# A change to a kernel

A Trainium2 kernel in raw Bass. Each change is traced through the code before it is run; then its result is given, and at the end why.

## The inputs

From the reference program:

~~~python
kernel_name = 'mk_gnn_ffn_d1_gnn_r8_5dc0b3'
~~~

The reference program's inputs, by name, type and shape:

~~~text
x: float32 [6250, 512]
src: int32 [106250]
dst: int32 [106250]
L0_gnn_Wh: float32 [4, 512, 128]
L0_gnn_att_src: float32 [4, 128]
L0_gnn_att_dst: float32 [4, 128]
L0_gnn_bias_h: float32 [4, 128]
L0_gnn_W_out: float32 [512, 512]
L0_gnn_b_out: float32 [512]
L0_gnn_gamma: float32 [512]
L0_gnn_beta: float32 [512]
L0_ffn_Wr_sp: float32 [512, 8]
L0_ffn_br_sp: float32 [8]
L0_ffn_Wr_fq: float32 [512, 8]
L0_ffn_br_fq: float32 [8]
L0_ffn_Ws1: float32 [512, 256]
L0_ffn_bs1: float32 [256]
L0_ffn_Ws2: float32 [256, 512]
L0_ffn_bs2: float32 [512]
L0_ffn_W1_sp: float32 [8, 512, 256]
L0_ffn_b1_sp: float32 [8, 256]
L0_ffn_W2_sp: float32 [8, 256, 512]
L0_ffn_b2_sp: float32 [8, 512]
L0_ffn_W1_fq: float32 [8, 512, 256]
L0_ffn_b1_fq: float32 [8, 256]
L0_ffn_W2_fq: float32 [8, 256, 512]
L0_ffn_b2_fq: float32 [8, 512]
~~~

## The kernel

This version passes the check below. Parts that the changes do not touch are left out, as marked.

~~~python
from contextlib import ExitStack
import concourse.bass as bass
from concourse import mybir
F32 = mybir.dt.float32
BF16 = mybir.dt.bfloat16
I32 = mybir.dt.int32
ALU = mybir.AluOpType
ACT = mybir.ActivationFunctionType
AX_X = mybir.AxisListType.X
P = 128
N = 6250
D = 512
KD = D // P
# ... lines 14 to 16 left out
NT = (N + P - 1) // P
NP = NT * P
LAST = N - (NT - 1) * P
GE = 256
NG = (E + GE - 1) // GE
PAD = NG * GE - E
U = NG + NT - 1
CP = 116
NC = U // CP
TU = 2 * U
SLOPE = 0.2
EPS = 1e-5
BIG = 1.0e30
FF = 256
# ... lines 31 to 37 stand in the diff
        ctx.enter_context(nc.allow_non_contiguous_dma(reason="small columns and index rows"))
        def dram(name, shape, dt=F32):
            if scratch == "Internal":
                return nc.dram_tensor(name, shape, dt).ap()
            return nc.dram_tensor("dbg_" + name, shape, dt, kind=scratch).ap()
        held = []
        def sem(name):
            held.append(nc.alloc_semaphore(name))
            return held[-1]
        def phase(run, *args):
            run(*args)
            nc.clear_and_free_semaphores(list(held))
            held.clear()
            nc.all_engine_barrier()
        def sems(name, n):
            return [sem(f"{name}{i}") for i in range(n)]
        def reused(eng, semaphore, value, n):
            if not isinstance(n, int) or n:
                eng.wait_ge(semaphore, value)
        def pipeline(eng, slots, total, stages, loops=()):
            rounds = total // slots
            def step(n, s, more=()):
                for lag, fn in (*stages, *more):
                    if s >= lag:
                        fn(n, s - lag)
                    elif not isinstance(n, int) or n:
                        fn(n - 1, s - lag + slots)
            for n in range(2):
                for s in range(slots):
                    step(n, s)
            first = 2
            for cut, more, at_cut in loops:
                with eng.Fori(first, cut) as i:
                    for s in range(slots):
                        step(i, s, more)
                at_cut()
                first = cut
            if first < rounds:
                with eng.Fori(first, rounds) as i:
                    for s in range(slots):
                        step(i, s)
            for t in range(rounds * slots, total + max(lag for lag, _ in stages)):
                for lag, fn in stages:
                    if t - lag < total:
                        fn((t - lag) // slots, (t - lag) % slots)
        def earlier(eng, semaphores, n, s, back, each=1):
            if s >= back:
                eng.wait_ge(semaphores[s - back], (n + 1) * each)
            elif not isinstance(n, int) or n:
                eng.wait_ge(semaphores[s - back + len(semaphores)], n * each)
        def sb(stack, name, shape, dt=F32):
            return stack.enter_context(nc.sbuf_tensor(name, shape, dt))
# ... lines 90 to 93 left out
        src_d = dram("src_d", [NG, GE], I32)
        dst_d = dram("dst_d", [NG, GE], I32)
        tile_d = dram("tile_d", [U], I32)
# ... lines 97 to 102 left out
        lg = sb(ctx, "lg", [P, NT, 2 * NE])
# ... lines 104 to 106 left out
        srcE = sb(edges, "srcE", [P, TU], I32)
        dlE = sb(edges, "dlE", [P, TU])
        trow = sb(edges, "trow", [1, U + 8], I32)
        hiE = sb(edges, "hiE", [P, TU])
        trow0 = sb(edges, "trow0", [1, U], I32)
        x9E = sb(edges, "x9E", [P, TU, 9])
        def constants():
            cz, ci = sem("cz"), sem("ci")
# ... lines 115 to 123 left out
        def project_nodes():
            S = 4
            with ExitStack() as c:
# ... lines 127 to 139 left out
                w_in, att_in, x_zero, passed = sem("w_in"), sem("att_in"), sem("x_zero"), sem("passedA")
                prod_ready, logits_ready = sems("prod_ready", S), sems("node_logits_ready", S)
                x_in, st_ready, mv_ready, ve_ready = sems("x_in", S), sems("st_ready", S), sems("mv_ready", S), sems("ve_ready", S)
                rstd_ready, xl_ready, xlT_ready, xT_ready = sems("rstd_ready", S), sems("xl_ready", S), sems("xlT_ready", S), sems("xT_ready", S)
                proj_ready, xp_ready, stored = sems("proj_ready", S), sems("xp_ready", S), sems("stored", S)
                def is_last(n, j):
                    return isinstance(n, int) and n * S + j == NT - 1
                with nc.Block() as block:
                    @block.sync
                    def _(sp):
                        def weights(n, j):
                            if isinstance(n, int) and n * S + j == 0:
# ... lines 152 to 155 left out
                        def load(n, j):
                            if is_last(n, j):
                                sp.wait_ge(x_zero, 1)
                                sp.dma_start(xin[0:LAST, j], a["x"][(NT - 1) * P:N, :]).then_inc(x_in[j], 16)
                            else:
                                reused(sp, xl_ready[j], n, n)
                                sp.dma_start(xin[:, j], a["x"][bass.ts(n * S + j, P), :]).then_inc(x_in[j], 16)
                        pipeline(sp, S, NT, [(0, load), (0, weights)])
                    @block.vector
                    def _(dve):
                        def stats(n, j):
                            if is_last(n, j):
# ... lines 168 to 176 left out
                        def normalise(n, j):
                            dve.wait_ge(rstd_ready[j], n + 1)
                            reused(dve, xlT_ready[j], n, n)
                            nc.vector.tensor_scalar(xl[:, j], xin[:, j], mv[:, j, 0:1], rstd[:, j, 0:1],
                                                    ALU.subtract, ALU.mult).then_inc(xl_ready[j], 1)
                        def copy_out(n, j):
                            dve.wait_ge(proj_ready[j], n + 1)
                            reused(dve, stored[j], n * 32, n)
                            reused(dve, prod_ready[j], n * 2, n)
                            nc.vector.tensor_copy(xp[:, j], psX[:, j % 2]).then_inc(xp_ready[j], 1)
                        def node_logits(n, j):
                            dve.wait_ge(prod_ready[j], n * 2 + 2)
                            nc.vector.tensor_reduce(aN[:, bass.ds(n * S + j, 1)].rearrange("p a e -> p (a e)"),
                                                    prod[:, j % 2].rearrange("p s h o -> p (s h) o"), AX_X, ALU.add).then_inc(logits_ready[j], 1)
                        pipeline(dve, S, NT, [(0, stats), (1, normalise), (3, copy_out), (4, node_logits)])
                    @block.gpsimd
                    def _(pool):
# ... lines 194 to 196 left out
                        def multiply(n, j):
                            if isinstance(n, int) and n * S + j == 0:
# ... lines 199 to 201 left out
                            for s in range(2):
                                nc.gpsimd.tensor_tensor(prod[:, j % 2, s].rearrange("p h o -> p (h o)"), xp[:, j],
                                                        att[:, s].rearrange("p h o -> p (h o)"), ALU.mult).then_inc(prod_ready[j], 1)
                        pipeline(pool, S, NT, [(0, deviation), (3, multiply)])
                    @block.tensor
                    def _(pe):
# ... lines 208 to 213 left out
                        def project(n, j):
                            if isinstance(n, int) and n * S + j == 0:
# ... lines 216 to 224 left out
                    def _(act):
# ... lines 226 to 229 left out
                        def store(n, j):
                            row = bass.ts(n * S + j, P)
                            act.wait_ge(xp_ready[j], n + 1)
                            act.dma_start(xp_d[row, :], xp[:, j]).then_inc(stored[j], 16)
                            act.wait_ge(logits_ready[j], n + 1)
                            act.dma_start(as_d[row, :], aN[:, bass.ds(n * S + j, 1), 0:H].rearrange("p a e -> p (a e)")).then_inc(stored[j], 16)
                        pipeline(act, S, NT, [(0, copy_turned), (4, store)])
                        for j in range(S):
                            act.wait_ge(stored[j], ((NT - 1 - j) // S + 1) * 32)
        def plan_units():
            with ExitStack() as c:
# ... lines 241 to 254 left out
                pad_set, edges_in, hi_in, iotas = sem("pad_set"), sem("edges_in"), sem("hi_in"), sem("iotas")
                rows_b, rows_out, lo_steps = sem("rows_b"), sem("rows_outB"), sem("lo_steps")
# ... lines 257 to 259 left out
                b1, key_b, gidx, rows_in, rows_f, tile_out, tile_in = (
                    sem("b1"), sem("key_b"), sem("gidx"), sem("rows_in"), sem("rows_f"), sem("tile_out"), sem("tile_in"))
                with nc.Block() as block:
# ... lines 263 to 300 left out
                    def _(dve):
# ... lines 302 to 320 left out
                        nc.vector.tensor_scalar(tbase[:], tu[:], float(P), None, ALU.mult).then_inc(b1, 1)
# ... lines 322 to 338 left out
        def rows_to_edges(pairs, tag):
            with ExitStack() as c:
                pt = ps(c, "pt" + tag, [P, 2, D])
                turned, copied = sem("turned" + tag), sem("copied" + tag)
# ... lines 343 to 359 left out
        def gather_logits():
            S, CU = 2, 8
            CT, VT = 2 * CU, 10
            CHUNKS = U // CU
            W = NT * H
            with ExitStack() as c:
# ... lines 366 to 377 left out
                ix = sb(c, "ixC", [P, S, CT - VT], I32)
# ... lines 379 to 381 left out
                iotas, prep, table_ready = sem("iotasC"), sem("prepC"), sem("table_ready")
                rows_in, ix_in, onehots = sems("rows_inC", S), sems("ix_inC", S), sems("onehots", S)
                dst_rows_in, dst_onehots, column_ready = sems("dst_rows_in", S), sems("dst_onehots", S), sem("column_ready")
                picked, selected, dst_picked, dst_kept = sems("picked", VT // 2), sems("selected", VT // 2), sems("dst_picked", S), sems("dst_kept", S)
                sel_read, gathered, kept, passed = sem("sel_read"), sems("gathered", S), sems("kept", S), sem("passedC")
                with nc.Block() as block:
                    @block.sync
                    def _(sp):
                        def load(n, s):
# ... lines 391 to 396 left out
                            sp.dma_start(ix[:, s], srcE[:, bass.ds((n * S + s) * CT + VT, CT - VT)]).then_inc(ix_in[s], 16)
                        pipeline(sp, S, CHUNKS, [(0, load)])
                    @block.gpsimd
                    def _(pool):
                        nc.gpsimd.iota(pidx[:], [[0, 1]], base=0, channel_multiplier=1).then_inc(iotas, 1)
                        nc.gpsimd.iota(hidx[:], [[1, NT], [0, H]], base=0, channel_multiplier=0).then_inc(iotas, 1)
                        def gather(n, s):
                            pool.wait_ge(ix_in[s], n * 16 + 16)
# ... lines 405 to 473 left out
                    def _(act):
# ... lines 475 to 485 left out
                        def keep(n, s):
                            act.wait_ge(gathered[s], n * (16 * (CT - VT)) + 16 * (CT - VT))
                            nc.scalar.copy(aE[:, bass.ds((n * S + s) * CT + VT, CT - VT), 0:H], gs[:, s]).then_inc(kept[s], 1)
# ... lines 489 to 491 left out
        def edges_to_rows():
            with ExitStack() as c:
                pt = ps(c, "ptC", [CP, 2, NC, P])
                turned, copied = sem("turnedC"), sem("copiedC")
# ... lines 496 to 512 left out
        def edge_softmax():
            with ExitStack() as c:
# ... lines 515 to 524 left out
                d1, rows_out, rows_back, car_out, car_back = (sem("d1"), sem("rows_out"), sem("rows_back"),
                                                              sem("car_out"), sem("car_back"))
                small_ready, carry_ready, logits_ready, exp_ready = sem("small_ready"), sem("carry_ready"), sem("logits_ready"), sem("exp_ready")
                self_summed = sem("self_summed")
                asv, aself, adst = aR[:, 0:H], aR[:, H:2 * H], aR[:, 2 * H:3 * H]
                with nc.Block() as block:
# ... lines 531 to 535 left out
                    def _(dve):
# ... lines 537 to 592 left out
                        for h in range(H):
                            link(nc.vector.tensor_tensor(fwd[:, h], fwd[:, h], aself[:, h], ALU.max))
                            for part in (asv, aself):
                                nc.vector.tensor_tensor(part[:, h], part[:, h], fwd[:, h], ALU.subtract).then_inc(logits_ready, 1)
# ... lines 597 to 600 left out
                    def _(act):
                        for h in range(H):
                            act.wait_ge(logits_ready, 2 * h + 2)
                            for part in (asv, aself):
                                nc.scalar.activation(part[:, h], part[:, h], ACT.Exp).then_inc(exp_ready, 1)
# ... lines 606 to 627 left out
        def aggregate():
            S, LAG = 8, 3
            UT = 2
            with ExitStack() as c:
                ix = sb(c, "ix", [P, S, UT], I32)
# ... lines 633 to 640 left out
                acc_zero, node_iota, node_row, passed = sem("acc_zero"), sem("node_iota"), sem("node_row"), sem("passedE")
                ix_in, g_in = sems("ix_in", S), sems("g_in", S * UT)
                weights_in, onehot_ready = sems("weights_in", S), sems("onehot_ready", S)
                scaled_act, scaled_dve, summed, added = sems("scaled_act", S), sems("scaled_dve", S), sems("summed", S), sems("added", S)
                def tiles(n, s):
                    return bass.ds(n * (S * UT) + s * UT, UT)
                with nc.Block() as block:
                    @block.sync
                    def _(sp):
                        def indices(n, s):
                            for k in range(UT):
                                reused(sp, g_in[s * UT + k], n * 16, n)
                            sp.dma_start(ix[:, s], srcE[:, tiles(n, s)]).then_inc(ix_in[s], 16)
                        pipeline(sp, S, U, [(0, indices)])
                    @block.gpsimd
                    def _(pool):
                        nc.gpsimd.iota(nodei[:], [[1, P]], base=0, channel_multiplier=0).then_inc(node_iota, 1)
                        def gather(n, s):
                            pool.wait_ge(ix_in[s], n * 16 + 16)
# ... lines 660 to 667 left out
                    def _(dve):
# ... lines 669 to 674 left out
                        ZT = -(-(NT - 1) // (2 * S))
                        def zero(n, s):
                            if isinstance(n, int) and n < 2:
                                first = 1 + (n * S + s) * ZT
                                nc.vector.memset(acc[:, first:min(NT, first + ZT)], 0.0).then_inc(acc_zero, 1)
# ... lines 680 to 689 left out
                        def scale(n, s):
                            for k in range(UT):
                                dve.wait_ge(g_in[s * UT + k], n * 16 + 16)
                                for h in range(2, H):
                                    nc.vector.tensor_scalar(g[:, s, k, h], g[:, s, k, h], x9[:, s, k, h:h + 1], None,
                                                            ALU.mult).then_inc(scaled_dve[s], 1)
# ... lines 696 to 740 left out
        def finish_nodes():
            S = 6
            with ExitStack() as c:
# ... lines 744 to 769 left out
                w_in, wT_turned, wT_ready, sums_ready = sem("w_inF"), sem("wT_turned"), sem("wT_ready"), sem("sums_ready")
                x_in, x_zero, passed = sems("x_inF", S), sem("x_zeroF"), sem("passedF")
                self_added, hh_ready, hT_turned, hT_ready = sems("self_added", S), sems("hh_ready", S), sems("hT_turned", S), sems("hT_ready", S)
                y_summed, y_ready, st_ready, mv_ready = sems("y_summed", S), sems("y_readyF", S), sems("st_readyF", S), sems("mv_readyF", S)
                ve_ready, rstd_ready, norm_steps = sems("ve_readyF", S), sems("rstd_readyF", S), sems("norm_steps", S)
                b_summed, b_ready, b_split, b_in = sem("b_summed"), sem("b_ready"), sem("b_split"), sem("b_in")
                xb_ready, x1_ready, x1b_ready = sems("xb_ready", S), sems("x1_ready", S), sems("x1b_ready", S)
                xl_ready, xl_turned, x2T_ready = sems("xl_readyF", S), sems("xl_turned", S), sems("x2T_ready", S)
                lg_summed, lg_ready, x2T_stored = sems("lg_summed", S), sems("lg_ready", S), sems("x2T_stored", S)
                xl_stored, z_stored = sems("xl_stored", S), sems("z_stored", S)
                LOADS = 8
                def is_last(n, j):
                    return isinstance(n, int) and n * S + j == NT - 1
                with nc.Block() as block:
                    @block.sync
                    def _(sp):
                        sp.dma_start(wo, a["W_out"].rearrange("(k p) i -> p k i", p=P)).then_inc(w_in, 16)
                        for b, bank in enumerate(("sp", "fq")):
                            sp.dma_start(wr[:, :, b * NE:(b + 1) * NE], a["Wr_" + bank].rearrange("(k p) e -> p k e", p=P)).then_inc(w_in, 16)
# ... lines 789 to 793 left out
                        def load(n, j):
# ... lines 795 to 797 left out
                            if is_last(n, j):
                                sp.wait_ge(x_zero, 1)
                                sp.dma_start(xin[0:LAST, j], a["x"][(NT - 1) * P:N, :]).then_inc(x_in[j], 16)
# ... lines 801 to 804 left out
                        def store(n, j):
                            sp.wait_ge(xl_ready[j], n + 1)
                            sp.dma_start(xl_d[bass.ts(n * S + j, P), :], xl[:, j % 3]).then_inc(xl_stored[j], 16)
                            sp.wait_ge(x1b_ready[j], n + 1)
                            sp.dma_start(z_d[bass.ts(n * S + j, P), :], x1b[:, j % 3]).then_inc(z_stored[j], 16)
                        pipeline(sp, S, NT, [(0, load), (S - 1, store)])
                    @block.gpsimd
                    def _(pool):
# ... lines 813 to 820 left out
                        def deviation(which):
                            def fn(n, j):
# ... lines 823 to 826 left out
                                nc.gpsimd.tensor_tensor(rstd[:, j, which, 1:2], ve[:, j, which, 1:2], rstd[:, j, which, 0:1],
                                                        ALU.mult).then_inc(rstd_ready[j], 1)
# ... lines 829 to 835 left out
                    def _(dve):
# ... lines 837 to 841 left out
                        nc.vector.tensor_scalar(rsum[:], accs[:, :, 8:9].to_broadcast([P, NT, H]), -1.0, 1.0, ALU.mult, ALU.add).then_inc(sums_ready, 1)
# ... lines 843 to 877 left out
                        def residual(n, j):
                            dve.wait_ge(y_ready[j], n + 1)
                            nc.vector.tensor_tensor(y[:, j % 2], y[:, j % 2], row["gamma"][:], ALU.mult).then_inc(norm_steps[j], 1)
# ... lines 881 to 930 left out
                    def _(act):
# ... lines 932 to 937 left out
                        def scale_heads(n, j):
                            act.wait_ge(self_added[j], n * 4 + 4)
                            for h in range(H):
                                cols = slice(h * HD, (h + 1) * HD)
                                nc.scalar.activation(xp[:, j, cols], xp[:, j, cols], ACT.Copy, scale=rsum[:, bass.ds(n * S + j, 1), h]).then_inc(hh_ready[j], 1)
# ... lines 943 to 952 left out
                        def copy_rows(n, j):
# ... lines 954 to 958 left out
                            act.dma_start(x2T_d[bass.ts(n * S + j, P), :], x2T[:, j % 2]).then_inc(x2T_stored[j], 16)
                        def copy_logits(n, j):
                            act.wait_ge(lg_summed[j], n + 1)
                            nc.scalar.copy(lg[:, bass.ds(n * S + j, 1)].rearrange("p a e -> p (a e)"), psR[:, 0, 0:2 * NE]).then_inc(lg_ready[j], 1)
                        pipeline(act, S, NT, [(3, normalise_out), (5, copy_rows), (4, normalise_residual), (6, copy_logits),
                                               (0, scale_heads), (0, copy_heads)])
                        for j in range(S):
                            for stored in (xl_stored, z_stored, x2T_stored):
                                act.wait_ge(stored[j], 16 * ((NT - 1 - j) // S + 1))
        def route():
            B2 = 2 * NE
            with ExitStack() as c:
# ... lines 971 to 982 left out
                br_in = sem("br_in")
# ... lines 984 to 1004 left out
                free = rec[:, NE:].rearrange("p e c -> p (e c)")
                xT, z = free[:, 0:S * D].rearrange("p (s d) -> p s d", d=D), free[:, S * D:2 * S * D].rearrange("p (s d) -> p s d", d=D)
                free = free[:, 2 * S * D:]
                ws1, ws2 = free[:, 0:KD * FF].rearrange("p (k f) -> p k f", f=FF), free[:, KD * FF:KD * FF + FF // P * D].rearrange("p (k o) -> p k o", o=D)
                free = free[:, KD * FF + FF // P * D:]
                ys, free = free[:, 0:2 * D].rearrange("p (s d) -> p s d", d=D), free[:, 2 * D:]
# ... lines 1011 to 1013 left out
                ws_in, xT_in, z_in = sem("ws_in"), sems("xT_inG", S), sems("z_inG", S)
                up_summed, hs_ready, down_summed = sems("up_summedG", S), sems("hs_ready", S), sems("down_summedG", S)
                ys_ready, z_ready, z_stored = sems("ys_ready", S), sems("z_ready", S), sems("z_storedG", S)
                staged, scattered = sems("staged", S), sems("scattered", S)
                g1, gz, g2, g3, g4, filled = sem("g1"), sem("gz"), sem("g2"), sem("g3"), sem("g4"), sem("filled")
                e_ready, e_done, perm_in, passed = sem("e_ready"), sem("e_done"), sem("perm_in"), sem("passedG")
# ... lines 1020 to 1022 left out
                def total_on(eng, unit, first):
                    def fn(n, j):
                        if (isinstance(n, int) and n < 2) == first:
                            eng.wait_ge(z_in[j], n * 16 + 16)
# ... lines 1027 to 1029 left out
                with nc.Block() as block:
                    @block.gpsimd
                    def _(pool):
                        nc.gpsimd.iota(iota8[:], [[0, 2], [1, NE]], base=0, channel_multiplier=0).then_inc(gz, 1)
                        nc.gpsimd.iota(prow[:], [[0, 1]], base=0, channel_multiplier=1).then_inc(gz, 1)
                        nc.gpsimd.iota(toki[:], [[P, NT]], base=0, channel_multiplier=1).then_inc(gz, 1)
                        nc.gpsimd.iota(jrow[:], [[1, ET]], base=0, channel_multiplier=0).then_inc(gz, 1)
# ... lines 1037 to 1043 left out
                        def scatter(n, j):
                            pool.wait_ge(staged[j], n * 2 + 2)
                            pool.sem_inc(passed, 1)
                            for b in range(2):
                                pool.indirect_dma_start(perm_d, bass.IndirectOffsetOnAxis(ap=idx[:, j, b:b + 1], axis=0),
                                                        tok[:, j:j + 1], None, bounds_check=2 * ET * P - 1,
                                                        oob_is_err=False).then_inc(scattered[j], 16)
                        pipeline(pool, S, NT, [(0, total_on(pool, nc.gpsimd, True)), (4, scatter)])
                    @block.sync
                    def _(sp):
                        for b, bank in enumerate(("sp", "fq")):
                            sp.dma_start(br[:, b * NE:(b + 1) * NE], a["br_" + bank].partition_broadcast(P)).then_inc(br_in, 16)
# ... lines 1056 to 1060 left out
                        def load(n, j):
                            tile = bass.ts(n * S + j, P)
                            reused(sp, up_summed[j], n, n)
                            sp.dma_start(xT[:, j], x2T_d[tile, :]).then_inc(xT_in[j], 16)
                            reused(sp, z_stored[j], n * 16, n)
                            sp.dma_start(z[:, j], z_d[tile, :]).then_inc(z_in[j], 16)
                        def load_expert(n, j):
                            if j == S - 1:
                                load_weights(sp, "sp", NE - 1 - n if isinstance(n, int) else n - 2)
                        pipeline(sp, S, NT, [(0, load), (0, load_expert)])
# ... lines 1071 to 1075 left out
                    def _(act):
                        act.wait_ge(ws_in, 48)
                        def exp(n, j):
                            if isinstance(n, int) and n * S + j == 1:
                                act.wait_ge(e_ready, 1)
                                nc.scalar.activation(ex[:], ex[:], ACT.Exp).then_inc(e_done, 1)
                        def gelu(n, j):
# ... lines 1083 to 1091 left out
                        def store(n, j):
                            act.wait_ge(z_ready[j], n + 1)
                            act.dma_start(z_d[bass.ts(n * S + j, P), :], z[:, j]).then_inc(z_stored[j], 16)
                        pipeline(act, S, NT, [(0, gelu), (1, copy_down), (0, exp), (3, store)])
# ... lines 1096 to 1098 left out
                    def _(pe):
                        def count(n, j):
                            if not isinstance(n, int) or n * S + j != 3:
# ... lines 1102 to 1123 left out
                        pipeline(pe, S, NT, [(0, count), (0, up), (1, down)])
                    @block.vector
                    def _(dve):
# ... lines 1127 to 1134 left out
                        link(nc.vector.tensor_scalar(real[:], far[:], float(LAST), None, ALU.is_lt))
                        link(nc.vector.tensor_scalar(far[:], real[:], -30000.0, 30000.0, ALU.mult, ALU.add))
# ... lines 1137 to 1140 left out
                        link(nc.vector.tensor_tensor(ohb, lgb, mx[:].unsqueeze(2).to_broadcast([P, 2 * NT, NE]), ALU.subtract))
                        link(nc.vector.tensor_copy(ex[:], oh[:]))
                        nc.vector.memset(slotf[:], 0.0).then_inc(e_ready, 1)
                        link(nc.vector.tensor_scalar(oh[:], oh[:], 0.0, -float(NE), ALU.is_equal, ALU.mult))
                        link(nc.vector.tensor_tensor(oh[:], oh[:], iota8f[:].unsqueeze(1).to_broadcast([P, NT, B2]), ALU.add))
                        link(nc.vector.tensor_reduce(mx[:], ohb, AX_X, ALU.min))
                        link(nc.vector.tensor_tensor(ohb, ohb, mx[:].unsqueeze(2).to_broadcast([P, 2 * NT, NE]), ALU.is_equal))
                        nc.vector.tensor_scalar(oh[:, NT - 1], oh[:, NT - 1], real[:, 0:1], None, ALU.mult).then_inc(g2, 1)
                        dve.wait_ge(e_done, 1)
                        link(nc.vector.tensor_reduce(gate[:], exb, AX_X, ALU.add))
                        link(nc.vector.reciprocal(gate[:], gate[:]))
# ... lines 1152 to 1156 left out
                        for k in range(B2):
                            link(nc.vector.tensor_tensor_scan(pre[:, :, k], ones[:, 0:NT], tot[:, :, k], 0.0, ALU.mult, ALU.add))
# ... lines 1159 to 1164 left out
                        for b in range(2):
                            link(nc.vector.tensor_tensor_scan(ends[:, b], ones[:, 0:NE], nt[:, b * NE:(b + 1) * NE], 0.0, ALU.mult, ALU.add))
                            link(nc.vector.tensor_tensor(base[:, b * NE:(b + 1) * NE], ends[:, b], nt[:, b * NE:(b + 1) * NE], ALU.subtract))
                            link(nc.vector.tensor_scalar(base[:, b * NE:(b + 1) * NE], base[:, b * NE:(b + 1) * NE], float(P), float(b * ET * P),
                                                         ALU.mult, ALU.add))
                        cumb = cum[:].rearrange(banks, b=2)
                        link(nc.vector.tensor_tensor(tot[:], cum[:], oh[:], ALU.mult))
                        link(nc.vector.tensor_reduce(posf[:], tot[:].rearrange(banks, b=2), AX_X, ALU.add))
                        link(nc.vector.tensor_tensor(cum[:], cum[:], base[:].unsqueeze(1).to_broadcast([P, NT, B2]), ALU.add))
                        link(nc.vector.tensor_tensor(cum[:], cum[:], oh[:], ALU.mult))
                        link(nc.vector.tensor_reduce(slotf[:], cumb, AX_X, ALU.add))
                        link(nc.vector.tensor_copy(slot[:].rearrange("p t b -> p (t b)"), slotf[:]))
                        link(nc.vector.tensor_scalar(slotf[:, 2 * NT - 2:2 * NT], slotf[:, 2 * NT - 2:2 * NT], far[:, 0:1], None, ALU.add))
                        link(nc.vector.tensor_copy(sci[:], slotf[:]))
                        link(nc.vector.scalar_tensor_tensor(gate[:], posf[:], float(CAP), gate[:], ALU.is_lt, ALU.mult))
                        link(nc.vector.tensor_copy(jrowf[:], jrow[:]))
                        for b in range(2):
                            link(nc.vector.tensor_tensor(ecmp[:, b], ends[0:1, b].unsqueeze(1).to_broadcast([1, ET, NE]),
                                                         jrowf[:].unsqueeze(2).to_broadcast([1, ET, NE]), ALU.is_le))
                            link(nc.vector.tensor_reduce(ef[:, b], ecmp[:, b], AX_X, ALU.add))
                            link(nc.vector.tensor_scalar(ef[:, b], ef[:, b], float(NE - 1), float(b * NE), ALU.min, ALU.add))
                        link(nc.vector.tensor_copy(erow[0:1, 4:], ef[:].rearrange("a b j -> a (b j)")))
                        def stage(n, j):
                            reused(dve, scattered[j], n * 32, n)
                            nc.vector.tensor_copy(idx[:, j], sci[:, bass.ds((n * S + j) * 2, 2)]).then_inc(staged[j], 1)
                            nc.vector.tensor_copy(tok[:, j:j + 1], toki[:, bass.ds(n * S + j, 1)]).then_inc(staged[j], 1)
                        pipeline(dve, S, NT, [(0, total_on(dve, nc.vector, False)), (0, stage)])
        def experts():
            S = 4
            UP, DOWN = 1, 3
            with ExitStack() as c:
                ix = sb(c, "ixH", [P, S], I32)
# ... lines 1197 to 1206 left out
                ix_in, x_in, x_turned, xT_ready = sems("ix_inH", S), sems("x_inH", S), sems("x_turnedH", S), sems("xT_readyH", S)
                up_summed, h_biased, h_ready, h_turned = sems("up_summedH", S), sems("h_biased", S), sems("h_readyH", S), sems("h_turned", S)
                hT_ready, down_summed, y_ready, y_stored = sems("hT_readyH", S), sems("down_summedH", S), sems("y_readyH", S), sems("y_storedH", S)
                passed, second_in = sem("passedH"), sem("second_in")
                def experts_of(eng):
                    window = []
                    def load(first, count):
                        return nc.values_load_multi_w_load_instructions(
                            erow[0:1, bass.ds(first, count)], [eng.engine], min_val=0, max_val=2 * NE - 1,
                            skip_runtime_bounds_check_because="a count of ends, held to the bank's experts")[1]
                    def load_round(n, j):
                        if j == 0 and not isinstance(n, int):
                            window[:] = load(n * S, 2 * S)
                    def expert(n, j, lag):
                        if isinstance(n, int):
                            return load(S + n * S + j, 1)[0]
                        return window[S + j] if j + lag < S else window[j]
# ... lines 1224 to 1233 stand in the diff
                def first_bank(eng):
                    eng.wait_ge(banks_in, 64 * NE)
                    return [(ET // S, (), lambda: eng.wait_ge(second_in, 64 * NE))]
                def with_parts(part, before=nothing):
                    return [(FIRST, (), before), (FIRST + 1, [(0, lambda n, j: part(True, n, j))], nothing),
                            (ROUNDS, [(0, lambda n, j: part(False, n, j))], nothing)]
                with nc.Block() as block:
                    @block.sync
                    def _(sp):
                        def load_expert(n, j):
                            if j == 0:
                                load_weights(sp, "fq", n - 2, second_in)
                        def indices(n, j):
                            reused(sp, x_in[j], n * 16, n)
                            sp.dma_start(ix[:, j:j + 1], perm[:, bass.ds(n * S + j, 1)]).then_inc(ix_in[j], 16)
                        def load_part(first, n, j):
# ... lines 1250 to 1258 stand in the diff
                    @block.gpsimd
                    def _(pool):
                        def gather(n, j):
                            pool.wait_ge(ix_in[j], n * 16 + 16)
                            reused(pool, x_turned[j], n, n)
                            pool.sem_inc(passed, 1)
                            pool.indirect_dma_start(xr[:, j], None, xl_d, bass.IndirectOffsetOnAxis(ap=ix[:, j:j + 1], axis=0)
                                                    ).then_inc(x_in[j], 16)
                        def gather_part(first, n, j):
                            pool.wait_ge(part_ix_in[j], (n - FIRST + 1) * 16)
                            if not first:
                                pool.wait_ge(part_ready[j], n - FIRST)
                            pool.sem_inc(passed, 1)
                            pool.indirect_dma_start(part_y[:, j], None, y_d[0:ET * P, :], bass.IndirectOffsetOnAxis(ap=part_ix[:, j:j + 1], axis=0)
                                                    ).then_inc(part_y_in[j], 16)
                        def outputs_stored():
                            for j in range(S):
                                pool.wait_ge(y_stored[j], ET // S * 16)
                        pipeline(pool, S, 2 * ET, [(0, gather)], with_parts(gather_part, outputs_stored))
                    @block.tensor
                    def _(pe):
# ... lines 1280 to 1287 left out
                        def up(n, j):
                            e = expert(n, j, UP)
# ... lines 1290 to 1301 left out
                        def down(n, j):
                            e = expert(n, j, DOWN)
# ... lines 1304 to 1309 left out
                        pipeline(pe, S, 2 * ET, [(0, load_round), (0, turn_rows), (UP, up), (2, turn_hidden), (DOWN, down)], second_bank)
                    @block.scalar
                    def _(act):
                        def copy_rows(n, j):
                            act.wait_ge(x_turned[j], n + 1)
                            earlier(act, up_summed, n, j, 2)
                            nc.scalar.copy(xT[:, j % 2], psT[:, j % 2]).then_inc(xT_ready[j], 1)
                        def gelu(n, j):
                            act.wait_ge(h_biased[j], n + 1)
                            earlier(act, h_turned, n, j, 2)
                            nc.scalar.activation(hr[:, j % 2], hp[:, j % 2], ACT.Gelu).then_inc(h_ready[j], 1)
# ... lines 1321 to 1332 stand in the diff
                        second_bank = first_bank(dve)
                        load_round, expert = experts_of(dve)
                        def bias_up(n, j):
                            e = expert(n, j, UP)
                            dve.wait_ge(up_summed[j], n + 1)
                            earlier(dve, h_ready, n, j, 2)
                            nc.vector.tensor_tensor(hp[:, j % 2], psU[:, j % 2, 0:FF], b1[:, e], ALU.add).then_inc(h_biased[j], 1)
                        def copy_hidden(n, j):
                            dve.wait_ge(h_turned[j], n + 1)
                            earlier(dve, down_summed, n, j, 2)
                            nc.vector.tensor_copy(hT[:, j % 2], psH[:, j % 2, 0:FF]).then_inc(hT_ready[j], 1)
                        def bias_down(n, j):
                            e = expert(n, j, DOWN)
                            dve.wait_ge(down_summed[j], n + 1)
                            earlier(dve, y_stored, n, j, 2, each=16)
                            nc.vector.tensor_tensor(y[:, j % 2], psD[:, j % 2], b2[:, e], ALU.add).then_inc(y_ready[j], 1)
# ... lines 1349 to 1407 stand in the diff
        phase(constants)
        aN = sb(edges, "aN", [P, NT, 2 * H])
        phase(project_nodes)
        if phases >= 2:
            with ExitStack() as soft:
                dstR = sb(soft, "dstR", [CP, NC, GE])
                dlR = sb(soft, "dlR", [CP, NC, GE])
                tbase = sb(soft, "tbase", [CP, NC])
                with ExitStack() as raw:
                    srcR = sb(raw, "srcR", [CP, NC, GE])
                    hiR = sb(raw, "hiR", [CP, NC, GE])
                    srcRi = sb(raw, "srcRi", [CP, NC, GE], I32)
                    dstRi = sb(raw, "dstRi", [CP, NC, GE], I32)
                    phase(plan_units)
                    phase(rows_to_edges, ((srcR, srcE[:]), (hiR, hiE[:]), (dlR, dlE[:])), "B")
                aR, rest = acc[0:CP, 0:3 * H * NC * GE], acc[0:CP, 3 * H * NC * GE:]
                aR = aR.rearrange("p (j q e) -> p j q e", j=3 * H, q=NC)
                aE = acc[:, 3 * H * NC * GE:3 * H * NC * GE + TU * 3 * H].rearrange("p (t j) -> p t j", t=TU)
                phase(gather_logits)
                phase(edges_to_rows)
                parts = rest[:, 0:12 * NC * GE].rearrange("p (j q e) -> p j q e", j=12, q=NC)
                fwd, bwd, penv, last1, penf, penb = parts[:, 0:H], parts[:, H:2 * H], parts[:, 8], parts[:, 9], parts[:, 10], parts[:, 11]
                phase(edge_softmax)
                phase(rows_to_edges, [(aR[:, h], x9E[:, :, h]) for h in range(2 * H)] + [(last1, x9E[:, :, 8])], "D")
                if scratch != "Internal" and phases == 2:
                    x9_d = dram("x9_d", [P, TU, 9])
                    with nc.Block() as block:
                        @block.sync
                        def _(sp):
                            x9o = sem("x9o")
                            sp.dma_start(x9_d, x9E[:]).then_inc(x9o, 16)
                            sp.wait_ge(x9o, 16)
        if phases >= 3:
            xl_d = dram("xl_d", [NP, D])
            x2T_d = dram("x2T_d", [NP, D])
            z_d = dram("z_d", [NP, D])
            y_d = dram("y_d", [2 * ET * P, D])
            perm_d = dram("perm_d", [2 * ET * P, 1], I32)
            with sums:
                with edges:
                    acc = acc[:].rearrange("p (t d) -> p t d", d=D)
                    phase(aggregate)
                if scratch != "Internal" and phases == 3:
                    acc_d, accs_d = dram("acc_d", [P, NT, D]), dram("accs_d", [P, NT, 9])
                    with nc.Block() as block:
                        @block.sync
                        def _(sp):
                            x9o = sem("x9o")
# ... lines 1456 to 1458 left out
                if phases > 3:
                    phase(finish_nodes)
            if phases > 4:
                gate = sb(ctx, "gate", [P, 2 * NT])
                slot = sb(ctx, "slot", [P, NT, 2], I32)
                perm = sb(ctx, "perm", [P, 2 * ET], I32)
                erow = sb(ctx, "erow", [1, 4 + 2 * ET], I32)
                with ExitStack() as weights:
                    rec = sb(weights, "rec", [P, 2 * NE, KD * FF + FF // P * D + FF + D])
                    W2, B1, B2 = KD * FF, KD * FF + FF // P * D, KD * FF + FF // P * D + FF
                    w1 = rec[:, :, 0:W2].rearrange("p e (k f) -> p e k f", f=FF)
                    w2 = rec[:, :, W2:B1].rearrange("p e (k o) -> p e k o", o=D)
                    b1, b2 = rec[:, :, B1:B2], rec[:, :, B2:]
                    banks_in = ctx.enter_context(nc.semaphore("banks_in"))
                    def load_weights(eng, bank, e, signal=banks_in):
                        to, e = bass.ds(e + NE * (bank == "fq"), 1), bass.ds(e, 1)
                        for rows, k in ((w1, "W1_"), (w2, "W2_")):
                            eng.dma_start(rows[:, to].rearrange("p e k f -> p (e k) f"), a[k + bank][e].rearrange("e (k p) f -> p (e k) f", p=P)
                                          ).then_inc(signal, 16)
                        for rows, k in ((b1, "b1_"), (b2, "b2_")):
# ... lines 1479 to 1486 stand in the diff
        "br_fq": "L0_ffn_br_fq", "Ws1": "L0_ffn_Ws1", "bs1": "L0_ffn_bs1", "Ws2": "L0_ffn_Ws2", "bs2": "L0_ffn_bs2",
        "W1_sp": "L0_ffn_W1_sp", "b1_sp": "L0_ffn_b1_sp", "W2_sp": "L0_ffn_W2_sp", "b2_sp": "L0_ffn_b2_sp",
        "W1_fq": "L0_ffn_W1_fq", "b1_fq": "L0_ffn_b1_fq", "W2_fq": "L0_ffn_W2_fq", "b2_fq": "L0_ffn_b2_fq"}
SCRATCH, PHASES = "Internal", 9
def kernel(**inputs):
    import numpy as np
    import concourse.bacc as bacc
# ... lines 1494 to 1499 left out
    out = nc.dram_tensor("out_x", (N, D), F32, kind="ExternalOutput").ap()
# ... lines 1501 to 1503 left out
~~~

## The check

Each version is built for the chip and then run in the instruction-level simulator with its race detector on. The run must end, and the outputs must be finite and agree with the reference within bounds. A version can fail by a data race, a semaphore race, a deadlock, NaN or inf, wrong values, a read of memory that it has not written, or a refusal by the build. The simulator fills memory that was never written with NaN and refuses most reads of bytes that still belong to an earlier tile.

## Change 1, to the kernel above

~~~diff
--- before.py
+++ after.py
@@ -31,7 +31,7 @@
 NE = 8
 CAP = 5120
 ET = NT + NE - 1
-SUMMED = NT - 1
+SUMMED = 40
 assert NC * CP == U
 def build(nc, a, out, scratch="Internal", phases=9):
     with ExitStack() as ctx:
@@ -1224,10 +1224,10 @@
                     return load_round, expert
                 ROUNDS, FIRST = 2 * ET // S, 2 * ET // S - SUMMED // S
                 free = rec[:, 0:NE].rearrange("p e c -> p (e c)")
-                part_y, part_z = (free[:, k * S * D:(k + 1) * S * D].rearrange("p (s d) -> p s d", d=D) for k in range(2))
+                part_y = free[:, SUMMED * D:(SUMMED + S) * D].rearrange("p (s d) -> p s d", d=D)
                 part_ix = sb(c, "part_ix", [P, S], I32)
                 part_ix_in, part_y_in, part_z_in = sems("part_ix_in", S), sems("part_y_in", S), sems("part_z_in", S)
-                part_ready, part_stored = sems("part_ready", S), sems("part_stored", S)
+                part_ready = sems("part_ready", S)
                 assert ET % S == 0 and SUMMED % S == 0 and FIRST >= ET // S + 2 and SUMMED < NT
                 def nothing():
                     pass
@@ -1250,9 +1250,8 @@
                             if not first:
                                 sp.wait_ge(part_y_in[j], (n - FIRST) * 16)
                             sp.dma_start(part_ix[:, j:j + 1], slot[:, bass.ds((n - FIRST) * S + j, 1), 0]).then_inc(part_ix_in[j], 16)
-                            if not first:
-                                sp.wait_ge(part_stored[j], (n - FIRST) * 16)
-                            sp.dma_start(part_z[:, j], z_d[bass.ts((n - FIRST) * S + j, P), :]).then_inc(part_z_in[j], 16)
+                            sp.dma_start(sums_z[:, bass.ds((n - FIRST) * S + j, 1)].rearrange("p a d -> p (a d)"),
+                                         z_d[bass.ts((n - FIRST) * S + j, P), :]).then_inc(part_z_in[j], 16)
                         pipeline(sp, S, 2 * ET, [(0, indices)], [
                             (2 + NE, [(0, load_expert)], nothing),
                             *with_parts(load_part, lambda: sp.wait_ge(y_ready[S - 1], ET // S))])
@@ -1321,12 +1320,8 @@
                         def store(n, j):
                             act.wait_ge(y_ready[j], n + 1)
                             act.dma_start(y_d[bass.ts(n * S + j, P), :], y[:, j % 2]).then_inc(y_stored[j], 16)
-                        def store_part(first, n, j):
-                            act.wait_ge(part_ready[j], n - FIRST + 1)
-                            act.dma_start(z_d[bass.ts((n - FIRST) * S + j, P), :], part_z[:, j]).then_inc(part_stored[j], 16)
-                        pipeline(act, S, 2 * ET, [(0, copy_rows), (UP, gelu), (DOWN, store)], with_parts(store_part))
+                        pipeline(act, S, 2 * ET, [(0, copy_rows), (UP, gelu), (DOWN, store)])
                         for j in range(S):
-                            act.wait_ge(part_stored[j], 16 * (SUMMED // S))
                             act.wait_ge(y_stored[j], 16 * (2 * ET // S))
                     @block.vector
                     def _(dve):
@@ -1349,59 +1344,72 @@
                         def add_part(first, n, j):
                             dve.wait_ge(part_z_in[j], (n - FIRST + 1) * 16)
                             dve.wait_ge(part_y_in[j], (n - FIRST + 1) * 16)
-                            nc.vector.scalar_tensor_tensor(part_z[:, j], part_y[:, j], gate[:, bass.ds(((n - FIRST) * S + j) * 2, 1)], part_z[:, j],
+                            total = sums_z[:, bass.ds((n - FIRST) * S + j, 1)].rearrange("p a d -> p (a d)")
+                            nc.vector.scalar_tensor_tensor(total, part_y[:, j], gate[:, bass.ds(((n - FIRST) * S + j) * 2, 1)], total,
                                                            ALU.mult, ALU.add).then_inc(part_ready[j], 1)
                         pipeline(dve, S, 2 * ET, [(0, load_round), (UP, bias_up), (2, copy_hidden), (DOWN, bias_down)],
                                  second_bank + with_parts(add_part))
         def combine():
-            S = 6
-            assert SUMMED == NT - 1
+            S, REST = 6, NT - SUMMED
+            assert REST <= 2 * S
             with ExitStack() as c:
-                ix = sb(c, "ixI", [P, S, 2], I32)
-                yb = sb(c, "yb", [P, S, 2, D])
-                z = sb(c, "zI", [P, S, D])
-                ix_in, y_in, z_in = sems("ix_inI", S), sems("y_inI", S), sems("z_inI", S)
+                ix = sb(c, "ixI", [P, S], I32)
+                free = rec[:, NE:].rearrange("p e c -> p (e c)")
+                yb, y0, zr = (free[:, k * D:(k + m) * D].rearrange("p (s d) -> p s d", d=D)
+                              for k, m in ((0, S), (S, REST), (S + REST, REST)))
+                ix_in, y_in, y0_in, z_in = sems("ix_inI", S), sems("y_inI", S), sems("y0_inI", REST), sem("z_inI")
                 part, o_ready, stored, passed = sem("partI"), sems("o_ready", S), sems("storedI", S), sem("passedI")
-                def is_last(n, s):
-                    return isinstance(n, int) and n * S + s == NT - 1
+                def tile_at(n, s):
+                    q = n * S + s
+                    return (SUMMED + q, True) if isinstance(q, int) and q < REST else (q - REST, False)
+                def total_of(n, s):
+                    t, rest = tile_at(n, s)
+                    return zr[:, t - SUMMED] if rest else sums_z[:, bass.ds(t, 1)].rearrange("p a d -> p (a d)")
                 with nc.Block() as block:
                     @block.sync
                     def _(sp):
+                        sp.dma_start(zr, z_d[SUMMED * P:, :].rearrange("(t p) d -> p t d", p=P)).then_inc(z_in, 16)
                         def load(n, s):
                             reused(sp, y_in[s], n * 16, n)
-                            sp.dma_start(ix[:, s], slot[:, bass.ds(n * S + s, 1)].rearrange("p a b -> p (a b)")).then_inc(ix_in[s], 16)
-                            reused(sp, stored[s], n * 16, n)
-                            sp.dma_start(z[:, s], z_d[bass.ts(n * S + s, P), :]).then_inc(z_in[s], 16)
+                            t, _ = tile_at(n, s)
+                            sp.dma_start(ix[:, s:s + 1], slot[:, bass.ds(t, 1), 1]).then_inc(ix_in[s], 16)
                         pipeline(sp, S, NT, [(0, load)])
                     @block.gpsimd
                     def _(pool):
                         def gather(n, s):
+                            t, rest = tile_at(n, s)
+                            if rest:
+                                pool.indirect_dma_start(y0[:, t - SUMMED], None, y_d, bass.IndirectOffsetOnAxis(ap=slot[:, t, 0:1], axis=0)
+                                                        ).then_inc(y0_in[t - SUMMED], 16)
                             pool.wait_ge(ix_in[s], n * 16 + 16)
                             reused(pool, o_ready[s], n, n)
                             pool.sem_inc(passed, 1)
-                            for b in (1, 0) if is_last(n, s) else (1,):
-                                pool.indirect_dma_start(yb[:, s, b], None, y_d, bass.IndirectOffsetOnAxis(ap=ix[:, s, b:b + 1], axis=0)
-                                                        ).then_inc(y_in[s], 16)
+                            pool.indirect_dma_start(yb[:, s], None, y_d, bass.IndirectOffsetOnAxis(ap=ix[:, s:s + 1], axis=0)
+                                                    ).then_inc(y_in[s], 16)
                         pipeline(pool, S, NT, [(0, gather)])
                     @block.vector
                     def _(dve):
+                        dve.wait_ge(z_in, 16)
                         def add(n, s):
-                            dve.wait_ge(z_in[s], n * 16 + 16)
-                            dve.wait_ge(y_in[s], n * 16 + (32 if is_last(n, s) else 16))
-                            first, second = (gate[:, bass.ds((n * S + s) * 2 + b, 1)] for b in range(2))
-                            if is_last(n, s):
-                                nc.vector.scalar_tensor_tensor(z[:, s], yb[:, s, 0], first, z[:, s], ALU.mult, ALU.add).then_inc(part, 1)
-                                dve.wait_ge(part, 1)
-                            nc.vector.scalar_tensor_tensor(z[:, s], yb[:, s, 1], second, z[:, s], ALU.mult, ALU.add).then_inc(o_ready[s], 1)
+                            t, rest = tile_at(n, s)
+                            total = total_of(n, s)
+                            first, second = (gate[:, bass.ds(t * 2 + b, 1)] for b in range(2))
+                            if rest:
+                                dve.wait_ge(y0_in[t - SUMMED], 16)
+                                nc.vector.scalar_tensor_tensor(total, y0[:, t - SUMMED], first, total, ALU.mult, ALU.add).then_inc(part, 1)
+                                dve.wait_ge(part, t - SUMMED + 1)
+                            dve.wait_ge(y_in[s], n * 16 + 16)
+                            nc.vector.scalar_tensor_tensor(total, yb[:, s], second, total, ALU.mult, ALU.add).then_inc(o_ready[s], 1)
                         pipeline(dve, S, NT, [(0, add)])
                     @block.scalar
                     def _(act):
                         def store(n, s):
                             act.wait_ge(o_ready[s], n + 1)
-                            if is_last(n, s):
-                                act.dma_start(out[(NT - 1) * P:N, :], z[0:LAST, s]).then_inc(stored[s], 16)
+                            t, _ = tile_at(n, s)
+                            if isinstance(t, int) and t == NT - 1:
+                                act.dma_start(out[(NT - 1) * P:N, :], total_of(n, s)[0:LAST]).then_inc(stored[s], 16)
                             else:
-                                act.dma_start(out[bass.ts(n * S + s, P), :], z[:, s]).then_inc(stored[s], 16)
+                                act.dma_start(out[bass.ts(t, P), :], total_of(n, s)).then_inc(stored[s], 16)
                         pipeline(act, S, NT, [(0, store)])
                         for s in range(S):
                             act.wait_ge(stored[s], 16 * ((NT - 1 - s) // S + 1))
@@ -1479,8 +1487,9 @@
                             eng.dma_start(rows[:, to].rearrange("p e f -> p (e f)"), a[k + bank][e].rearrange("e f -> (e f)").partition_broadcast(P)
                                           ).then_inc(signal, 16)
                     phase(route)
+                    sums_z = rec[:, 0:NE].rearrange("p e c -> p (e c)")[:, 0:SUMMED * D].rearrange("p (t d) -> p t d", d=D)
                     phase(experts)
-                phase(combine)
+                    phase(combine)
 _INS = {"x": "x", "src": "src", "dst": "dst", "Wh": "L0_gnn_Wh", "att_src": "L0_gnn_att_src", "att_dst": "L0_gnn_att_dst",
         "bias_h": "L0_gnn_bias_h", "W_out": "L0_gnn_W_out", "b_out": "L0_gnn_b_out", "gamma": "L0_gnn_gamma",
         "beta": "L0_gnn_beta", "Wr_sp": "L0_ffn_Wr_sp", "br_sp": "L0_ffn_br_sp", "Wr_fq": "L0_ffn_Wr_fq",
~~~

### Trace

1. Hunks in order.
 - `SUMMED` goes 48 → 40.
 - Experts: `part_y` moves to the end of `rec[:, 0:NE]`, `part_z` goes, and `part_stored` goes.
 - `load_part`: the z tile lands in `sums_z[:, (n-FIRST)*S+j]`, and the `part_stored` wait is removed.
 - Scalar queue: `store_part` and its final waits are removed.
 - `add_part`: adds in place in `sums_z`.
 - `combine`: new order through `tile_at`; new buffers `yb`, `y0`, `zr` in `rec[:, NE:]`; new `y0_in`; single `z_in`.
 - End: `sums_z` is named between the two phases, and `combine` moves inside `weights`.

2. Constants. NT = 49, LAST = 106, ET = 56, ROUNDS = 28, FIRST = 28 − 10 = 18. The assert needs 40 % 4 = 0, 18 >= 16 and 40 < 49, and all hold. One `rec` row per expert is 1024 + 1024 + 256 + 512 = 2816 floats, so eight experts give 22528. `part_y` ends at (40 + 4) * 512 = 22528, an exact fit; `sums_z` takes 0..20480, so the two are disjoint. `combine` uses (6 + 9 + 9) * 512 = 12288 of 22528. No allocation grows.

3. Does `sums_z` overwrite first-bank weights still in use? At the cut n = 18 the sync queue runs `sp.wait_ge(y_ready[S - 1], ET // S)`, value 14. That is `bias_down` of tile 55, which waited `down_summed` of that tile. VectorE is strict FIFO, and matmuls complete in program order per the Trainium skill's TensorE page, so earlier reads of `w1`, `w2`, `b1`, `b2` in the bank are over. Rounds 14 onward use the second bank. For `part_y`, the pool waits every `y_stored[j]` at 14 * 16. This closes.

4. Names and indices. `sums_z` is assigned before `phase(experts)` and read through the closure. In the loop n = 18..27, the index runs from 0 to 9 * 4 + 3 = 39, inside 40. Each slot is loaded once, so the destination bytes need no reuse wait.

5. The removed `part_stored` wait also did other work: what orders successive loads on one `part_z_in[j]`? Take j = 0.
 - n = 18: the sync queue issues the index load (`part_ix_in[0]` += 16), then the z load of tile 0 (`part_z_in[0]` += 16).
 - Pool `gather_part` waits `part_ix_in[0]` >= 16, gathers, and raises `part_y_in[0]` to 16. It does not wait on `part_z_in`.
 - n = 19: the sync queue runs `sp.wait_ge(part_y_in[j], (n - FIRST) * 16)`, value 16, issues the index load, and at once issues the z load of tile 4, again `.then_inc(part_z_in[j], 16)`.
 - VectorE for n = 18 runs `dve.wait_ge(part_z_in[j], (n - FIRST + 1) * 16)`, value 16.
 So the question is whether tile 0's z load must have landed before tile 4's is issued.

6. The possible chains for that order are tested one by one.
 - `part_y_in[0]` >= 16 proves the index load and the gather, not the z load.
 - `indices(19, 0)` waits `x_in[0]` >= 304, which is `gather(18, 0)`; that waited `x_turned[0]` >= 18, a transpose of round 17. No `add_part` of round 18 lies there.
 - Pool's `part_ready[j]` wait at n = 18 is skipped as the first trip. At n = 19 its value is 1, but it stands in the pool's gather for round 19; the sync queue's z load of round 19 does not depend on it.
 - Both z loads share the sync queue. The Trainium skill's DMA page says completion is not FIFO per issuing engine.
 No chain closes it. The removed `sp.wait_ge(part_stored[j], ...)` supplied the order: `part_stored` followed `part_ready`, which followed the VectorE wait on the old z load.

7. Consequence. Two loads can be in flight on `part_z_in[0]`, and the wait for 16 can be met by a mixture of their increments. The DMA page describes this exactly: two DMAs in flight sharing one semaphore let an intermediate wait pass before the first has fully landed. VectorE could then read `sums_z` tile 0 before its bytes arrive. A middle trip is alike: at n = 23 the wait is 96, and the z load of n = 24 needs only `part_y_in` >= 96. At n = 27 nothing follows, so the last value, 160, is sound. In time, the z load of n = 18 probably lands before the gather that depends on the index load, so the numbers may come out right; the missing order does not depend on timing.

8. The other semaphores there. `part_ix_in[j]`: the next index load follows `part_y_in`, whose gather waited the old index load. `part_y_in[j]`: gather n + 1 waits `part_ready[j]`, after VectorE waited gather n. Both are ordered. For deadlock, VectorE at (n, j) needs only gathers of that step, which need transposes of a round before; no cycle appears.

9. `combine`. `pipeline` unrolls q = 0..11, loops n = 2..7, and ends with q = 48. q = 0..8 gives tiles 40..48; q = 9..48 gives 0..39. The loop covers 3..38. `part` counts 1..9 against `t - SUMMED + 1`. `zr` is rows 5120..6271, 9 * 128 rows. `y0` has one semaphore per tile. `ix`, `yb` reuse is held by `y_in` and `o_ready`. Tile 48 falls at n = 1, s = 2, and stores 106 rows. The final `stored` waits are 144 for s = 0 and 128 otherwise, each the full count, so several stores in flight cannot mislead them.

10. Weighing. Space, indices, lifetimes and `combine` hold. The one fault is `part_z_in[j]`, missing an order from the first to the second z load of each slot; it is a matter of semaphore increments before it is one of stale bytes. The forecast is a semaphore race in the experts phase, with the data race on `sums_z` as its shadow.

Verdict before the run: it fails with a semaphore race (chance of passing: 10 in 100).

### Result

The version failed with a semaphore race.

~~~text
SemaphoreRace: DVE (I-10987) waits for semaphore $159 part_z_in0 >= 16, which can be met by SP (I-8962) (incremented it to 16) and also by SP (I-9018) (incremented it to 32): on hardware the wait may pass after either.
~~~

## Trying a fix

Steps 5 to 7 already found it: `part_z_in0 >= 16` is VectorE's round-18 wait in `add_part`; SP (I-8962), reaching 16, is the first z load, and SP (I-9018), reaching 32, is the round-19 one, unordered once the `part_stored` wait went.

~~~diff
--- before.py
+++ after.py
@@ -1251,4 +1251,6 @@
                                 sp.wait_ge(part_y_in[j], (n - FIRST) * 16)
                             sp.dma_start(part_ix[:, j:j + 1], slot[:, bass.ds((n - FIRST) * S + j, 1), 0]).then_inc(part_ix_in[j], 16)
+                            if not first:
+                                sp.wait_ge(part_z_in[j], (n - FIRST) * 16)
                             sp.dma_start(sums_z[:, bass.ds((n - FIRST) * S + j, 1)].rearrange("p a d -> p (a d)"),
                                          z_d[bass.ts((n - FIRST) * S + j, P), :]).then_inc(part_z_in[j], 16)
~~~

The sync queue now issues each z load only after all earlier increments of that slot's `part_z_in[j]`, so the later increment follows those that VectorE counted. The wait rests only on loads already issued, hence no cycle, and no buffer or store returns. In `combine`, `ix_in`, `y_in` and `o_ready` are chained and `y0_in` and `z_in` are used once. The remaining risk is a fault there that the first one hid. Chance of passing: 86 in 100.

The patched version passed the check.

The pass confirms that the `part_z_in[j]` wait settles the race without a deadlock under the checker; no run was made on a chip. It is a cure: a slot's next z load is issued only once the last has landed. It gives up the overlap of those two loads. The same wait for the current round's load before the gather in `gather_part` should also do, through `part_y_in[j]` (not run).

## Why change 1 failed

The rule that decides the case is about increments that a wait did not count: one is safe when it is ordered after the wait, or after the increments that the wait counted. The message names two increments that can meet the one wait, and the version that orders the second after the first passed. Before the change the store-back protected these lines, since it began only after VectorE's add. The Trainium skill's DMA page adds that two DMAs in flight on one semaphore can pass a wait early, so a chip could add into a tile that is not all there (not run).

The trace in hindsight. The forecast was right. Step 5 asked the deciding question and step 6 tested the chains; steps 5 to 7 hold on what decides the case, and the middle trip at n = 23 recounts to 96. Step 8's "needs only gathers of that step" is too narrow: `add_part` also waits for the z load of that step on `part_z_in[j]`. The pass of the patched version bears out the conclusions of steps 8 and 9 under the checker. Step 6's link from `x_in` to `x_turned` rests partly on PE lines left out.

To carry over. When a change removes a wait, such as the reuse wait of a buffer, check whether it also ordered a later DMA's increment of a shared semaphore after an earlier wait on that semaphore, or after the increments which that wait counted. This holds even if each load now has its own destination.
